# A change to a kernel

A Trainium2 kernel in raw Bass for eight cores. Each change is traced through the code before it is run; then its result is given, and at the end why.

## The inputs

From the reference program:

~~~python
kernel_name = 'mk_seq_preln_d1_jaxref_1024_9a1183'
def setup_inputs(seed: int = 0):
    np.random.seed(seed)
    _w = jnp.asarray
    def _L0_attn_setup():
        import jax, jax.numpy as jnp
        import numpy as np
        SCALE = 1024 ** (-0.5)
        key = jax.random.key(seed)
        ks = jax.random.split(key, 5)
        b, s, d = (4, 4096, 1024)
        x = jax.random.normal(ks[0], (b, s, d), dtype=jnp.float32)
        w_std = (2.0 / (d + d)) ** 0.5
        Wq = jax.random.normal(ks[1], (d, d), dtype=jnp.float32) * w_std
        Wk = jax.random.normal(ks[2], (d, d), dtype=jnp.float32) * w_std
        Wv = jax.random.normal(ks[3], (d, d), dtype=jnp.float32) * w_std
        Wr = jax.random.normal(ks[4], (d, d), dtype=jnp.float32) * w_std
        return {'x': x, 'Wq': Wq, 'Wk': Wk, 'Wv': Wv, 'Wr': Wr}
    _L0_attn_in = _L0_attn_setup()
    def _L0_ffn_setup():
        import jax, jax.numpy as jnp
        import numpy as np
        DIM = 1024
        MOE_INTER = 1024
        SHARED_INTER = 1024
        N_EXPERTS = 6
        TOP_K = 2
        ROUTE_SCALE = 1.0
        B, S = (8, 4096)
        STD = 0.02 / np.sqrt(DIM)
        STD_I = 0.02 / np.sqrt(MOE_INTER)
        key = jax.random.key(seed)
        ks = jax.random.split(key, 10)
        inp = {'x': jax.random.normal(ks[0], (B, S, DIM), dtype=jnp.float32), 'gate_w': jax.random.normal(ks[1], (N_EXPERTS, DIM), dtype=jnp.float32) * STD, 'gate_b': jnp.zeros((N_EXPERTS,), dtype=jnp.float32), 'ew1': jax.random.normal(ks[2], (N_EXPERTS, MOE_INTER, DIM), dtype=jnp.float32) * STD, 'ew2': jax.random.normal(ks[3], (N_EXPERTS, DIM, MOE_INTER), dtype=jnp.float32) * STD_I, 'ew3': jax.random.normal(ks[4], (N_EXPERTS, MOE_INTER, DIM), dtype=jnp.float32) * STD, 'fc1': jax.random.normal(ks[5], (SHARED_INTER, DIM), dtype=jnp.float32) * STD, 'fc2': jax.random.normal(ks[6], (SHARED_INTER, DIM), dtype=jnp.float32) * STD, 'fc3': jax.random.normal(ks[7], (DIM, SHARED_INTER), dtype=jnp.float32) * STD_I}
        return inp
    _L0_ffn_in = _L0_ffn_setup()
    _d = {
        "L0_attn_x": _L0_attn_in["x"],
        "L0_attn_Wq": _L0_attn_in["Wq"],
        "L0_attn_Wk": _L0_attn_in["Wk"],
        "L0_attn_Wv": _L0_attn_in["Wv"],
        "L0_attn_Wr": _L0_attn_in["Wr"],
        "L0_ffn_gate_w": _L0_ffn_in["gate_w"],
        "L0_ffn_gate_b": _L0_ffn_in["gate_b"],
        "L0_ffn_ew1": _L0_ffn_in["ew1"],
        "L0_ffn_ew2": _L0_ffn_in["ew2"],
        "L0_ffn_ew3": _L0_ffn_in["ew3"],
        "L0_ffn_fc1": _L0_ffn_in["fc1"],
        "L0_ffn_fc2": _L0_ffn_in["fc2"],
        "L0_ffn_fc3": _L0_ffn_in["fc3"],
    }
    _x0 = _d["L0_attn_x"]
    _d["L0_attn_x"] = jax.random.normal(jax.random.fold_in(jax.random.key(seed), 1), (8, 4096, 1024), dtype=_x0.dtype)
    del _x0
    return _d
~~~

## The kernel

This version passes the check below. Parts that the changes do not touch are left out, as marked.

~~~python
import numpy as np
import ml_dtypes
from contextlib import ExitStack
import concourse.bass as bass
import concourse.mybir as mybir
from concourse.bass_utils import run_bass_kernel_spmd
F32 = mybir.dt.float32
BF16 = mybir.dt.bfloat16
I32 = mybir.dt.int32
U32 = mybir.dt.uint32
AX = mybir.AxisListType.X
OP = mybir.AluOpType
AF = mybir.ActivationFunctionType
DM = 1024
NC_K = DM // 128
NE = 6
S = 4096
NT = S // 128
NSLAB = NT // 4
# ... lines 20 to 27 stand in the diff
C_IOTA = 4
C_REV = C_IOTA + 194
C_EB = C_REV + 6
C_N = C_EB + 6
def build_program():
    nc = bass.Bass("TRN2", target_bir_lowering=False)
    x_in = nc.dram_tensor("x", [S, DM], F32, kind="ExternalInput").ap()
    xt_in = nc.dram_tensor("xt", [NT, 128, DM], F32, kind="ExternalInput").ap()
    wq_in = nc.dram_tensor("wq", [DM, DM], F32, kind="ExternalInput").ap()
    wk_in = nc.dram_tensor("wk", [DM, DM], F32, kind="ExternalInput").ap()
    wvt_in = nc.dram_tensor("wvt", [DM, DM], F32, kind="ExternalInput").ap()
    wr_in = nc.dram_tensor("wr", [DM, DM], F32, kind="ExternalInput").ap()
    gwt_in = nc.dram_tensor("gwt", [DM, 8], F32, kind="ExternalInput").ap()
    gbt_in = nc.dram_tensor("gbt", [128, NE], F32, kind="ExternalInput").ap()
    ew13_in = nc.dram_tensor("ew13", [NE * 128, 2 * NC_K * DM], F32,
                             kind="ExternalInput").ap()
    ew2_in = nc.dram_tensor("ew2", [NE * 128, NC_K * DM], F32,
                            kind="ExternalInput").ap()
    fc_in = [nc.dram_tensor(f"fc{i}t", [DM, DM], F32, kind="ExternalInput").ap()
# ... lines 47 to 52 left out
    out_hbm = nc.dram_tensor("out", [S + 128, DM], F32, kind="ExternalOutput").ap()
    rows_hbm = nc.dram_tensor("ln2_rows", [S + 128, DM], BF16, kind="Internal").ap()
    list_hbm = nc.dram_tensor("tok_list", [128 * LCOL, 2], F32, kind="Internal").ap()
    t13_hbm = nc.dram_tensor("ew13_bf", [NE * 128, 2 * NC_K * DM], BF16,
                             kind="Internal").ap()
    t2_hbm = nc.dram_tensor("ew2_bf", [NE * 128, NC_K * DM], BF16,
                            kind="Internal").ap()
    def wsrc(w):
        return w.rearrange("(c p) f -> p c f", p=128)
    es = ExitStack()
    with es:
        sb = lambda n, shp, dt: es.enter_context(nc.sbuf_tensor(n, shp, dt))
        sem = lambda n: es.enter_context(nc.semaphore(n))
        def overlay(specs):
            st = ExitStack()
            got = [st.enter_context(nc.sbuf_tensor(n, [128, w], dt))
                   for n, w, dt in specs]
            st.close()
            return got
# ... lines 72 to 75 left out
        gbt = sb("gbt_sb", [128, NE], F32)
        gw_bf = sb("gw_bf", [128, NC_K * 8], BF16)
        r32 = sb("r32", [128, NT], F32)
        rstd = sb("rstd", [128, NT], F32)
        cols = sb("cols", [128, 64], F32)
        gkf = sb("gkf", [128, 8], F32)
        rzc_t = [sb("rzc0", [128, 1], BF16), sb("rzc1", [128, 1], BF16)]
        ft0, ft1 = sb("ft0", [128, 72], F32), sb("ft1", [128, 72], F32)
        ft2, ft3 = sb("ft2", [128, 72], F32), sb("ft3", [128, 72], F32)
        widx, tidx = sb("widx", [128, 72], U32), sb("tidx", [128, 72], U32)
        tw, endc = sb("tw", [128, 72], F32), sb("endc", [128, 8], F32)
        nti, ntf = sb("nti", [128, 8], I32), sb("ntf", [128, 8], F32)
# ... lines 88 to 118 stand in the diff
            ("rzb0", 128, BF16), ("rzb1", 128, BF16), ("junk", DM, BF16)])
        hb, s0, s1, *ln2 = overlay(
            [("hb", 9 * 512, BF16), ("silu0", 512, F32), ("silu1", 512, F32)]
            + [(f"ln2_{i}", DM, BF16) for i in range(4)])
        _h, lg, th, pr, ea, eb, oh1, oh2, m4, posi, pay, adr, ohs, cx = overlay([
            ("h_pad", 9 * 512 + 2048, BF16), ("lg", NCOL, F32), ("th", NCOL, F32),
            ("pr", NCOL, F32), ("ea", NCOL, F32), ("eb", NCOL, F32), ("oh1", NCOL, F32),
            ("oh2", NCOL, F32), ("m4", 4 * NT, F32), ("posi", 6 * NT, I32),
            ("pay", 4 * NT, F32), ("adr", 2 * NT, U32), ("ohs", NCOL, BF16),
            ("cx", NCOL + NE, BF16)])
        ht0, ht1, ht2, _h2, sR, g0, g1, g2, gt0, gt1 = overlay([
# ... lines 130 to 132 left out
        es.enter_context(nc.sbuf_tensor("region_w", [128, 11 * DM + 768], BF16))
        fc = [fc0, fc1, fc2]
        p_b, e_b, w_b, rzb = [p0, p1], [e0, e1], [w0, w1], [rzb0, rzb1]
        silu_b = [s0, s1]
        g_b, gt_b, ht_b = [g0, g1, g2], [gt0, gt1, gt2, gt3], [ht0, ht1, ht2]
        hr_b, y_b = [hr0, hr1], [yb0, yb1, yb2]
        w13 = [wA13, wB13, wC13]
        w2 = [wA2, wB2, wC2]
        v8 = lambda w: w[:].rearrange("p (c f) -> p c f", c=NC_K)
        wq_v, wk_v, wp_v, wvt_v, wr_v = v8(wq), v8(wk), v8(wp), v8(wvt), v8(wr)
        fc_v = [v8(w) for w in fc]
        xT_v = xT[:].rearrange("p (i c t) -> p i c t", i=NT, c=NC_K)
# ... lines 145 to 151 left out
        v6 = lambda b: b[:].rearrange("p (q e) -> p q e", e=NE)
# ... lines 153 to 167 left out
        Pm = [es.enter_context(nc.psum_tensor(f"P{i}", [128, DM], F32)) for i in range(3)]
        ph = ExitStack()
        GQ = ph.enter_context(nc.psum_tensor("GQ", [128, DM], F32))
        ph.close()
        ph = ExitStack()
        gkP = ph.enter_context(nc.psum_tensor("gkP", [128, 8], F32))
        ph.close()
        TB = es.enter_context(nc.psum_tensor("TB", [128, DM], BF16))
        pg = es.enter_context(nc.psum_tensor("pg", [128, 512], F32))
        hbank = lambda n: Pm[1 + n // 2][:, (n % 2) * 512:(n % 2 + 1) * 512]
        s_ident, s_tri, s_cst = sem("s_ident"), sem("s_tri"), sem("s_cst")
        s_gbt, s_gw, s_pay = sem("s_gbt"), sem("s_gw"), sem("s_pay")
        s_wq = [sem(f"s_wq{i}") for i in range(4)]
        s_wk, s_wv, s_wr = sem("s_wk"), sem("s_wv"), sem("s_wr")
        s_fc = [sem(f"s_fc{i}") for i in range(3)]
        s_xt = [sem(f"s_xt{i}") for i in range(11)]
        s_x = [sem(f"s_xrow{i}") for i in range(4)]
        s_zst, s_li, s_cv, s_lsc, s_ll = (sem("s_zst"), sem("s_li"), sem("s_cv"),
                                          sem("s_lsc"), sem("s_ll"))
        s_l2 = [sem(f"s_lrow{i}") for i in range(4)]
        s_w13 = [sem(f"s_wone{i}") for i in range(3)]
        s_w2 = [sem(f"s_wtwo{i}") for i in range(3)]
        s_g = [sem(f"s_g{i}") for i in range(3)]
        s_gt = [sem(f"s_gt{i}") for i in range(4)]
        s_ht = [sem(f"s_ht{i}") for i in range(3)]
        s_ys = sem("s_ys")
        s_vself, s_aself, s_gself = sem("s_vself"), sem("s_aself"), sem("s_gself")
        s_ones, s_zero = sem("s_ones"), sem("s_zero")
        s_wqc, s_wkc, s_cmk, s_pf = sem("s_wqc"), sem("s_wkc"), sem("s_cmk"), sem("s_pf")
        s_mv, s_sum, s_nm, s_r32 = sem("s_mv"), sem("s_sum"), sem("s_nm"), sem("s_r32")
        s_nb, s_exp, s_rz, s_rzb = sem("s_nb"), sem("s_exp"), sem("s_rz"), sem("s_rzb")
        s_gqb, s_rzc, s_wk2 = sem("s_gqb"), sem("s_rzc"), sem("s_wk2")
        s_vsum, s_nmv, s_wvc = sem("s_vsum"), sem("s_nmv"), sem("s_wvc")
        s_gkf, s_wrs, s_fe, s_rstd = sem("s_gkf"), sem("s_wrs"), sem("s_fe"), sem("s_rstd")
        s_x1, s_mv2, s_nb2, s_norm = sem("s_x1"), sem("s_mv2"), sem("s_nb2"), sem("s_norm")
        s_evt, s_silu, s_hb, s_ye = sem("s_evt"), sem("s_silu"), sem("s_hb"), sem("s_ye")
        s_lg, s_th, s_oh, s_pos = sem("s_lg"), sem("s_th"), sem("s_oh"), sem("s_pos")
        s_tab, s_sel = sem("s_tab"), sem("s_sel")
        s_rsilu, s_hrow, s_yev = sem("s_rsilu"), sem("s_hrow"), sem("s_yev")
        t_cm, t_q, t_gq, t_k, t_gk = (sem("t_cm"), sem("t_q"), sem("t_gq"), sem("t_k"),
                                      sem("t_gk"))
        t_f, t_r, t_tr, t_g, t_rank, t_cnt = (sem("t_f"), sem("t_r"), sem("t_tr"),
                                              sem("t_g"), sem("t_rank"), sem("t_cnt"))
        t_h1, t_h3, t_y = sem("t_h1"), sem("t_h3"), sem("t_y")
        t_r1, t_r3, t_ry = sem("t_r1"), sem("t_r3"), sem("t_ry")
        CMK_AT = 20
        uq = lambda i: 1 + i if i < CMK_AT else 2 + i
        UCMK = 1 + CMK_AT
        uk = lambda j: NT + 2 + j
# ... lines 217 to 225 stand in the diff
        tile_of = lambda n: FIRST[ORDER[n]] + step_of[n]
        with nc.Block() as block:
            @block.sync
            def _(y):
                y.dma_start(out=cst[:], in_=cst_in).then_inc(s_cst, 16)
                for i in range(4):
                    y.dma_start(out=xr[i][:], in_=x_in[i*128:(i+1)*128, :]
                                ).then_inc(s_x[i], 16)
                y.dma_start(out=ident[:], in_=ident_in).then_inc(s_ident, 16)
                y.dma_start(out=tri[:], in_=tri_in).then_inc(s_tri, 16)
                y.dma_start(out=gbt[:], in_=gbt_in).then_inc(s_gbt, 16)
                for i in range(4, NT):
                    y.wait_ge(s_r32, i - 3)
# ... lines 239 to 241 left out
                y.dma_start(out=out_hbm[S:S + 128, :], in_=zero[:]).then_inc(s_zst, 16)
# ... lines 243 to 245 left out
                            in_=list_in.rearrange("(p n) two -> p (n two)", p=128)
                            ).then_inc(s_li, 16)
                def x_load(n):
                    if n >= NX:
                        y.wait_ge(s_os[n % NX], 16 * (n // NX))
                        y.wait_ge(s_norm, n - NX + 1)
                    y.dma_start(out=xs[n % NX][:], in_=x_in[n*128:(n+1)*128, :]
                                ).then_inc(s_sl[n % NX], 16)
                def row_store(n):
# ... lines 255 to 278 stand in the diff
                        x_load(n + NX - 2)
# ... lines 280 to 293 stand in the diff
                    y.wait_ge(s_hrow, n + 1)
                    if n >= 3:
                        y.wait_ge(t_ry, n - 2)
                    else:
                        y.wait_ge(t_y, 8 * NSLAB)
                    y.dma_start_transpose(out=ht_v[n % 3], in_=hr_b[n % 2][:]
                                          ).then_inc(s_ht[n % 3], 16)
                for s in range(NSLAB):
                    if s == 4:
                        y.wait_ge(s_lsc, 16 * 2 * NT)
                        y.dma_start(
                            out=lst[:],
                            in_=list_hbm.rearrange("(p n) two -> p (n two)", p=128)
                            ).then_inc(s_ll, 16)
# ... lines 308 to 320 stand in the diff
                        g_turn(n + 3)
                    h_turn(n)
            @block.gpsimd
            def _(g):
                g.dma_start(out=gw_v[:, :, 0:8],
                            in_=gwt_in.rearrange("(c p) f -> p c f", p=128)
                            ).then_inc(s_gw, 16)
                for k in range(4):
                    g.dma_start(out=wq_v[:, 2*k:2*k+2, :],
                                in_=wsrc(wq_in)[:, 2*k:2*k+2, :]).then_inc(s_wq[k], 16)
# ... lines 331 to 355 left out
                g.dma_start(out=wk[:], in_=wsrc(wk_in)).then_inc(s_wk, 16)
# ... lines 357 to 359 left out
                for i in range(NT):
# ... lines 361 to 370 left out
                    if CMK_AT < i <= CMK_AT + 8:
                        c = i - CMK_AT - 1
                        g.wait_ge(s_cmk, 1)
                        g.tensor_tensor(out=wk_v[:, c, :], in0=wk_v[:, c, :], in1=cmk[:],
                                        op=OP.subtract).then_inc(s_wkc, 1)
                    if i == 22:
                        g.dma_start(out=wvt[:], in_=wsrc(wvt_in)).then_inc(s_wv, 16)
                    if i == 26:
                        g.dma_start(out=wr[:], in_=wsrc(wr_in)).then_inc(s_wr, 16)
# ... lines 380 to 394 stand in the diff
                        g.wait_ge(t_gk, j - 1)
                    g.tensor_tensor(out=w_b[j % 2][:], in0=p_b[j % 2][:],
                                    in1=e_b[j % 2][:], op=OP.mult).then_inc(s_wk2, 1)
                    c = (j - 6) // 3
                    if (j - 6) % 3 or not 0 <= c < NC_K:
                        continue
                    g.wait_ge(s_vsum, c + 1)
# ... lines 402 to 408 stand in the diff
                    p = n % 3
                    g.wait_ge(s_mv2, n + 1)
                    if n >= 3:
                        g.wait_ge(s_norm, n - 2)
                    k = step(g.tensor_scalar(out=vtmp, in0=mv[p][:, 1:2],
                                             scalar1=1e-5, scalar2=1.0, op0=OP.add,
                                             op1=OP.mult))
                    g.wait_ge(s_gself, k)
                    k = step(g.tensor_tensor(out=r2[p], in0=vtmp, in1=neghalf,
                                             op=OP.pow))
                    g.wait_ge(s_gself, k)
                    g.tensor_scalar(out=nb2[p], in0=mv[p][:, 0:1], scalar1=r2[p],
# ... lines 421 to 437 stand in the diff
                    g.indirect_dma_start(
# ... lines 439 to 444 stand in the diff
                    g.indirect_dma_start(
                        out=w13[k][:], out_offset=None, in_=t13_hbm,
                        in_offset=bass.IndirectOffsetOnAxis(ap=widx[:, i:i+1], axis=0),
                        bounds_check=last_row, oob_is_err=False
                        ).then_inc(s_w13[k], 16)
                def load2(n):
                    k, i = ORDER[n], tile_of(n)
                    g.indirect_dma_start(
                        out=w2[k][:], out_offset=None, in_=t2_hbm,
                        in_offset=bass.IndirectOffsetOnAxis(ap=widx[:, i:i+1], axis=0),
                        bounds_check=last_row, oob_is_err=False
                        ).then_inc(s_w2[k], 16)
                later = lambda n: next((m for m in range(n + 1, NTILE)
                                        if ORDER[m] == ORDER[n]), None)
# ... lines 459 to 461 left out
                    if n >= 3:
                        g.wait_ge(s_gt[(n - 3) % 4], 16 * ((n - 3) // 4 + 1))
                    g.indirect_dma_start(
                        out=g_b[n % 3][:], out_offset=None, in_=rows_hbm,
                        in_offset=bass.IndirectOffsetOnAxis(ap=tidx[:, t:t+1], axis=0)
                        ).then_inc(s_g[n % 3], 16)
                def y_scatter(n):
                    t = tile_of(n)
                    g.wait_ge(s_yev, n + 1)
# ... lines 471 to 478 stand in the diff
                        in_=y_b[n % 3][:], in_offset=None, compute_op=OP.add
# ... lines 480 to 503 stand in the diff
                        g_rows(n + 5)
                    if later(n) is not None:
                        g.wait_ge(t_r3, n + 1)
                        load13(later(n))
                    if n >= 2 and later(n - 2) is not None:
                        g.wait_ge(t_ry, n - 1)
                        load2(later(n - 2))
                    if n >= 3:
                        y_scatter(n - 3)
                for n in range(NTILE - 3, NTILE):
                    y_scatter(n)
                g.wait_ge(s_ys, 16 * NTILE)
            @block.tensor
            def _(t):
# ... lines 518 to 534 left out
                for i in range(NT):
# ... lines 536 to 549 left out
                    for c in range(NC_K):
                        if i == 0:
                            t.wait_ge(s_wqc, c + 1)
                        for h in range(2):
                            ins = t.matmul(Pm[u % 3][:, h*512:(h+1)*512],
                                           xT_v[:, i, c, :],
# ... lines 556 to 571 left out
                for j in range(NT):
                    u = uk(j)
                    t.wait_ge(s_pf, u - 2)
                    for h in range(2):
                        for c in range(NC_K):
                            ins = t.matmul(Pm[u % 3][:, h*512:(h+1)*512],
                                           xT_v[:, j, c, :],
# ... lines 579 to 592 left out
                for c in range(NC_K):
                    t.wait_ge(s_wrs, c + 1)
                    for n in range(4):
# ... lines 596 to 598 left out
                        if c == NC_K - 1:
                            ins.then_inc(t_f, 1)
                for n in range(4, 16):
                    if n >= 6:
                        t.wait_ge(s_fe, n - 5)
# ... lines 604 to 607 left out
                    ins.then_inc(t_f, 1)
                def r_mm(n):
                    if n >= 3:
                        t.wait_ge(s_x1, n - 2)
                    for h in range(2):
                        for c in range(NC_K):
                            if n == 0 and h == 0:
                                t.wait_ge(s_fe, max(12, 2 * c + 2))
                            ins = t.matmul(rbank(n)[:, h*512:(h+1)*512], xT_v[:, n, c, :],
# ... lines 617 to 619 left out
                def turn(n):
                    t.wait_ge(s_norm, n + 1)
# ... lines 622 to 630 left out
                def gate(n):
# ... lines 632 to 634 left out
                    for c in range(NC_K):
                        ins = t.matmul(pg[:, NE*n:NE*n+NE], xT_v[:, n, c, :],
                                       gw_v[:, c, 0:NE],
# ... lines 638 to 643 left out
                    if n >= 3:
                        gate(n - 3)
                def h_mm(s, j):
                    m = 8 * s + j
                    if m == 0:
                        t.wait_ge(s_fc[0], 16)
                        t.wait_ge(s_fc[1], 16)
                    if m < 2:
                        t.wait_ge(s_x1, NT - 2 + m)
                    else:
# ... lines 654 to 660 stand in the diff
                        t.wait_ge(s_hb, m - 1)
# ... lines 662 to 668 stand in the diff
                    t.wait_ge(s_hb, 8 * s + 8)
                    if s == 0:
                        t.wait_ge(s_fc[2], 16)
                        t.wait_ge(s_x1, NT)
                    for k in range(8):
                        tt, h = k // 2, k % 2
                        if 8 * s + k >= 2:
                            t.wait_ge(s_ye, 8 * s + k - 1)
                        for j in range(NC_K):
                            ins = t.matmul(Pm[0][:, h*512:(h+1)*512],
                                           chunk(s, j)[:, tt*128:(tt+1)*128],
                                           fc_v[2][:, j, h*512:(h+1)*512],
                                           start=(j == 0), stop=(j == NC_K - 1))
                        ins.then_inc(t_y, 1)
                def layer1(n):
                    k = ORDER[n]
                    t.wait_ge(s_gt[n % 4], 16 * (n // 4 + 1))
                    t.wait_ge(s_w13[k], 16 * (step_of[n] + 1))
                    for m in range(2):
                        if n == 0:
                            t.wait_ge(s_hb, 8 * NSLAB - 1 + m)
# ... lines 690 to 698 left out
                def layer2(n):
                    k = ORDER[n]
                    t.wait_ge(s_ht[n % 3], 16 * (n // 3 + 1))
                    t.wait_ge(s_w2[k], 16 * (step_of[n] + 1))
                    if n == 0:
                        t.wait_ge(s_ye, 8 * NSLAB)
                    else:
                        t.wait_ge(s_yev, n)
                    for h in range(2):
                        for j in range(NC_K):
                            ins = t.matmul(Pm[0][:, h*512:(h+1)*512],
                                           ht_v[n % 3][:, j, :],
                                           w2_v[k][:, j, h*512:(h+1)*512],
                                           start=(j == 0), stop=(j == NC_K - 1))
                    ins.then_inc(t_ry, 1)
                for s in range(NSLAB):
                    for j in range(NC_K):
# ... lines 716 to 721 left out
                        if s == 1 and j == 1:
                            t.wait_ge(s_oh, 1)
                            t.wait_ge(s_tri, 16)
                            t.matmul(pg[:, 192:384], tri[:], ohs[:], start=True, stop=False)
                            t.matmul(pg[:, 192:384], ones_bf[:], cx[:, 0:NCOL],
                                     start=False, stop=True)
                            t.matmul(pg[:, 384:390], ones_bf[:], cx[:, NCOL:NCOL+NE],
                                     start=True, stop=True).then_inc(t_rank, 1)
                        if s > 0 and j == 0:
                            y_mm(s - 1)
# ... lines 732 to 739 stand in the diff
            @block.vector
            def _(v):
                own = [0]
                def step(ins):
                    own[0] += 1
                    ins.then_inc(s_vself, 1)
                    return own[0]
                def chain(ins):
                    v.wait_ge(s_vself, step(ins))
# ... lines 749 to 754 left out
                def ln1_stats(i):
                    v.wait_ge(s_x[i % 4], 16 * (i // 4 + 1))
                    if i >= 3:
                        v.wait_ge(s_r32, i - 2)
# ... lines 759 to 778 left out
                for i in range(NT):
# ... lines 780 to 786 left out
                    v.wait_ge(s_r32, i + 1)
# ... lines 788 to 837 left out
                for n in range(16):
                    a, h = n // 2, n % 2
                    v.wait_ge(t_f, n + 1)
                    v.tensor_tensor(out=wp_v[:, a, h*512:(h+1)*512],
                                    in0=Pm[(n // 2) % 3][:, h*512:(h+1)*512],
                                    in1=wq_v[:, a, h*512:(h+1)*512], op=OP.add
                                    ).then_inc(s_fe, 1)
                v.wait_ge(s_rstd, 1)
                def x1_stats(n):
                    xb = xs[n % NX]
                    v.wait_ge(s_sl[n % NX], 16 * (n // NX + 1))
                    v.wait_ge(t_r, n + 1)
                    v.scalar_tensor_tensor(out=xb[:], in0=rbank(n)[:],
                                           scalar=rstd[:, n:n+1], in1=xb[:],
                                           op0=OP.mult, op1=OP.add).then_inc(s_x1, 1)
                    v.wait_ge(s_x1, n + 1)
# ... lines 854 to 856 left out
                tiles = lambda ap: ap.unsqueeze(2).to_broadcast([128, NT, NE])
                experts = lambda ap: ap.unsqueeze(1).to_broadcast([128, NT, NE])
                def route_a():
# ... lines 860 to 863 left out
                    v.tensor_tensor(out=v6(lg), in0=pg[:, 0:NCOL].rearrange(
                        "p (q e) -> p q e", e=NE), in1=experts(gbt[:]), op=OP.add
                        ).then_inc(s_lg, 1)
                def first_of(src, top, hot):
# ... lines 868 to 871 left out
                    chain(v.tensor_tensor(out=v6(eb), in0=v6(ea),
                                          in1=experts(cst[:, C_REV:C_REV+NE]),
# ... lines 874 to 877 left out
                def route_b():
                    v.wait_ge(s_th, 1)
                    chain(v.tensor_scalar(out=pr[:], in0=th[:], scalar1=0.5, scalar2=0.5,
                                          op0=OP.mult, op1=OP.add))
                    first_of(pr, 0, oh1)
                def route_c():
                    chain(v.scalar_tensor_tensor(out=pr[:], in0=oh1[:], scalar=-4.0,
                                                 in1=pr[:], op0=OP.mult, op1=OP.add))
                    first_of(pr, NT, oh2)
                def route_d():
                    chain(v.tensor_tensor(out=ea[:], in0=oh1[:], in1=oh2[:], op=OP.add))
                    chain(v.tensor_copy(out=ohs[:], in_=ea[:]))
                    a, b = ea, eb
                    for d in (1, 2, 4, 8, 16):
                        w = NE * d
                        v.tensor_copy(out=b[:, 0:w], in_=a[:, 0:w])
                        chain(v.tensor_tensor(out=b[:, w:NCOL], in0=a[:, w:NCOL],
                                              in1=a[:, 0:NCOL-w], op=OP.add))
                        a, b = b, a
                    chain(v.memset(cx[:, 0:NE], 0.0))
                    v.tensor_copy(out=cx[:, NE:NCOL+NE], in_=a[:]).then_inc(s_oh, 1)
                    chain(v.scalar_tensor_tensor(out=m4[:, 2*NT:3*NT], in0=m4[:, 0:NT],
                                                 scalar=1e-8, in1=m4[:, NT:2*NT],
                                                 op0=OP.add, op1=OP.add))
# ... lines 902 to 907 left out
                def place():
                    v.wait_ge(t_rank, 1)
                    v.wait_ge(s_oh, 1)
                    chain(v.tensor_tensor(out=v6(ea), in0=pg[:, NCOL:2*NCOL].rearrange(
                        "p (q e) -> p q e", e=NE),
                        in1=experts(cst[:, C_EB:C_EB+NE]), op=OP.add))
# ... lines 914 to 923 left out
                    v.scalar_tensor_tensor(out=adr[:], in0=posi[:, 2*NT:4*NT],
                                           scalar=float(LCOL), in1=posi[:, 4*NT:6*NT],
                                           op0=OP.mult, op1=OP.add).then_inc(s_pos, 1)
                iota = lambda n: cst[:, C_IOTA:C_IOTA + n]
                def tables_a():
                    chain(v.tensor_scalar(out=nti[:, 0:6], in0=pg[:, 384:390], scalar1=127.0,
                                          scalar2=None, op0=OP.add))
# ... lines 931 to 934 left out
                    for e in range(1, NE):
                        chain(v.tensor_tensor(out=endc[:, e:e+1], in0=endc[:, e-1:e],
                                              in1=ntf[:, e:e+1], op=OP.add))
                def tables_b():
# ... lines 939 to 943 left out
                    for e in range(1, NE):
                        v.scalar_tensor_tensor(out=ft0[:], in0=iota(72),
                                               scalar=endc[:, e:e+1], in1=ft0[:],
                                               op0=OP.is_ge, op1=OP.add)
# ... lines 948 to 953 left out
                def tables_c():
                    chain(v.scalar_tensor_tensor(out=ft2[:], in0=ft0[:], scalar=float(NT),
                                                 in1=iota(72), op0=OP.mult, op1=OP.add))
# ... lines 957 to 961 left out
                    chain(v.tensor_scalar(out=ft0[:], in0=ft0[:], scalar1=float(NE - 1),
# ... lines 963 to 965 left out
                    for i in FIRST[1:]:
                        v.memset(ft1[:, i:i+1], 1.0)
                    chain(v.tensor_scalar(out=ft3[:], in0=ft0[:], scalar1=128.0,
                                          scalar2=ccol(C_P4096), op0=OP.mult, op1=OP.add))
                    v.scalar_tensor_tensor(out=widx[:], in0=ft1[:], scalar=-4096.0,
                                           in1=ft3[:], op0=OP.mult, op1=OP.add
# ... lines 972 to 984 left out
                                                 op1=OP.mult, accum_out=self_[:, 0:1]))
                    v.tensor_copy(out=tidx[:, i:i+1], in_=self_[:, 0:1]
                                  ).then_inc(s_sel, 1)
                def h_mult(s, j):
                    v.wait_ge(s_silu, 8 * s + j + 1)
                    v.wait_ge(t_h3, 8 * s + j + 1)
                    if 8 * s + j >= 9:
                        v.wait_ge(t_y, 8 * ((8 * s + j - 9) // 8 + 1))
                    v.tensor_tensor(out=chunk(s, j), in0=silu_b[j % 2][:],
# ... lines 994 to 1006 stand in the diff
                    v.wait_ge(t_r3, n + 1)
                    if n >= 2:
                        v.wait_ge(s_ht[(n - 2) % 3], 16 * ((n - 2) // 3 + 1))
                    v.tensor_tensor(out=hr_b[n % 2][:], in0=sR[:], in1=Pm[2][:],
                                    op=OP.mult).then_inc(s_hrow, 1)
                n_sel = [0]
                def next_select(s):
                    if s >= 5:
                        select(n_sel[0])
# ... lines 1016 to 1018 left out
                for s in range(NSLAB):
# ... lines 1020 to 1033 left out
                for k in range(8):
                    y_add(NSLAB - 1, k)
                    next_select(NSLAB - 1)
                for n in range(1, NTILE):
                    hr_mult(n)
                    if n_sel[0] < NTILE:
                        next_select(NSLAB)
            @block.scalar
            def _(s_):
# ... lines 1043 to 1049 left out
                def root(n, src, scale):
                    if n:
                        s_.wait_ge(s_r32, n)
                    chain(s_.activation(out=lnv, in_=src, func=AF.Ln, bias=ccol(C_EPS),
                                        scale=scale))
                    s_.activation(out=r32[:, n:n+1], in_=lnv, func=AF.Exp,
                                  bias=ccol(C_NL32), scale=-0.5).then_inc(s_r32, 1)
# ... lines 1057 to 1115 left out
                def norm(n):
# ... lines 1117 to 1121 left out
                    s_.activation(out=ln2[n % 4][:], in_=xs[n % NX][:], func=AF.Identity,
                                  bias=nb2[p], scale=r2[p]).then_inc(s_norm, 1)
# ... lines 1124 to 1143 left out
                for s in range(NSLAB):
# ... lines 1145 to 1157 left out
                for n in range(NTILE):
# ... lines 1159 to 1161 left out
                    else:
                        s_.wait_ge(s_hb, 8 * NSLAB)
# ... lines 1164 to 1167 left out
                y_scale(NTILE - 2)
                y_scale(NTILE - 1)
# ... lines 1170 to 1175 left out
def make_in_maps(L0_attn_x, L0_attn_Wq, L0_attn_Wk, L0_attn_Wv, L0_attn_Wr,
# ... lines 1177 to 1183 left out
    gbt = np.tile(f32(L0_ffn_gate_b).reshape(1, NE), (128, 1))
    blocked = lambda a: T2(a).reshape(NE, NC_K, 128, DM).transpose(0, 2, 1, 3)
# ... lines 1186 to 1192 left out
    cst[:, C_REV:C_REV + NE] = NE - np.arange(NE)
    cst[:, C_EB:C_EB + NE] = np.arange(NE) * S
# ... lines 1195 to 1199 left out
    shared = {"wq": f32(L0_attn_Wq), "wk": f32(L0_attn_Wk),
              "wvt": T2(L0_attn_Wv), "wr": f32(L0_attn_Wr),
              "gwt": gwt, "gbt": np.ascontiguousarray(gbt),
              "ew13": np.ascontiguousarray(ew13.reshape(NE * 128, 2 * NC_K * DM)),
              "ew2": np.ascontiguousarray(
                  blocked(L0_ffn_ew2).reshape(NE * 128, NC_K * DM)),
# ... lines 1206 to 1221 left out
~~~

## The check

Each version is built for the chip and then run in the instruction-level simulator with its race detector on. The run must end, and the outputs must be finite and agree with the reference within bounds. A version can fail by a data race, a semaphore race, a deadlock, NaN or inf, wrong values, a read of memory that it has not written, or a refusal by the build. The simulator fills memory that was never written with NaN and refuses most reads of bytes that still belong to an earlier tile.

## Change 1, to the kernel above

~~~diff
--- before.py
+++ after.py
@@ -20,8 +20,10 @@
 NTILE = 2 * NT + NE - 1
 NX = 12
 NCOL = NT * NE
-ORDER = [0, 1] * 3 + [0, 1, 2] * 17 + [0, 2] * 6
-FIRST = [0, 26, 46]
+ORDER = [0, 0, 1, 0, 1] + [0, 1, 2] * 20 + [2, 0, 2, 2]
+FIRST = [0, 24, 46]
+SLABS = [5, 6, 7, 4, 3, 2, 1, 0]
+KEPT = 12
 LCOL = NE * NT + 1
 LN32 = float(np.log(32.0))
 C_EPS, C_NL32, C_P4096 = 0, 1, 2
@@ -88,31 +90,32 @@
         selj, self_ = sb("selj", [128, LCOL], F32), sb("self", [128, 2], F32)
         lst = sb("lst", [128, 2 * LCOL], F32)
         xT = overlay([("xT", NT * DM, BF16)])[0]
-        wB13, wB2, yb0, yb1, yb2, hr0, hr1 = overlay([
-            ("wB13", 2 * NC_K * DM, BF16), ("wB2", NC_K * DM, BF16),
+        yb0, yb1, yb2, hr0, hr1, wB13, wB2 = overlay([
             ("yb0", DM, F32), ("yb1", DM, F32), ("yb2", DM, F32),
-            ("hr0", DM, BF16), ("hr1", DM, BF16)])
+            ("hr0", DM, BF16), ("hr1", DM, BF16),
+            ("wB13", 2 * NC_K * DM, BF16), ("wB2", NC_K * DM, BF16)])
         es.enter_context(nc.sbuf_tensor("region_x", [128, NT * DM], BF16))
-        wq, wk = overlay([("wq_sb", NC_K * DM, BF16), ("wk_sb", NC_K * DM, BF16)])
-        fc0, wp = overlay([("fc0", NC_K * DM, BF16), ("wp", NC_K * DM, BF16)])
-        _a, *ys = overlay([("a_pad", NC_K * DM, BF16)]
-                          + [(f"ys{i}", DM, F32) for i in range(4)])
+        wq = overlay([("wq_sb", NC_K * DM, BF16)])[0]
+        xsA = overlay([(f"xs{i}", DM, F32) for i in range(8, NX)])
+        wA2 = overlay([("wA2", NC_K * DM, BF16)])[0]
+        es.enter_context(nc.sbuf_tensor("region_a", [128, NC_K * DM], BF16))
+        wk = overlay([("wk_sb", NC_K * DM, BF16)])[0]
+        wp = overlay([("wp", NC_K * DM, BF16)])[0]
+        ys = overlay([(f"ys{i}", DM, F32) for i in range(4)])
+        gt2, gt3 = overlay([("gt2", DM, BF16), ("gt3", DM, BF16)])
+        es.enter_context(nc.sbuf_tensor("region_b", [128, NC_K * DM], BF16))
+        wvt, wr = overlay([("wvt_sb", NC_K * DM, BF16), ("wr_sb", NC_K * DM, BF16)])
+        fc2, fc1 = overlay([("fc2", NC_K * DM, BF16), ("fc1", NC_K * DM, BF16)])
         wC13 = overlay([("wC13", 2 * NC_K * DM, BF16)])[0]
-        es.enter_context(nc.sbuf_tensor("region_ab", [128, 2 * NC_K * DM], BF16))
-        wvt = overlay([("wvt_sb", NC_K * DM, BF16)])[0]
-        fc2 = overlay([("fc2", NC_K * DM, BF16)])[0]
-        gt2, gt3 = overlay([("gt2", DM, BF16), ("gt3", DM, BF16)])
-        es.enter_context(nc.sbuf_tensor("region_c", [128, NC_K * DM], BF16))
-        wr = overlay([("wr_sb", NC_K * DM, BF16)])[0]
-        fc1 = overlay([("fc1", NC_K * DM, BF16)])[0]
-        wC2 = overlay([("wC2", NC_K * DM, BF16)])[0]
-        es.enter_context(nc.sbuf_tensor("region_d", [128, NC_K * DM], BF16))
+        es.enter_context(nc.sbuf_tensor("region_cd", [128, 2 * NC_K * DM], BF16))
         *xr, cmk, cmq, zero, ones_d = overlay([(f"xr{i}", DM, F32) for i in range(4)] + [
             ("cmk", DM, F32), ("cmq", DM, BF16), ("zero", DM, F32),
             ("ones_d", 128, BF16)])
-        xs = overlay([(f"xs{i}", DM, F32) for i in range(NX)])
-        wA13, wA2 = overlay([("wA13", 2 * NC_K * DM, BF16), ("wA2", NC_K * DM, BF16)])
+        fc0, *xsF = overlay([("fc0", NC_K * DM, BF16)]
+                            + [(f"xs{i}", DM, F32) for i in range(8)])
+        wC2, wA13 = overlay([("wC2", NC_K * DM, BF16), ("wA13", 2 * NC_K * DM, BF16)])
         es.enter_context(nc.sbuf_tensor("region_f", [128, 3 * NC_K * DM], BF16))
+        xs = xsF + xsA
         p0, p1, gqb, e0, e1, w0, w1, rzb0, rzb1, junk = overlay([
             ("p0", DM, F32), ("p1", DM, F32), ("gqb", DM, F32),
             ("e0", DM, BF16), ("e1", DM, BF16), ("w0", DM, BF16), ("w1", DM, BF16),
@@ -217,9 +220,15 @@
         NU = 2 * NT + 2
         xt_sem = lambda i: s_xt[i] if i < 4 else s_xt[3 + i // 4]
         s_sl = [sem(f"s_sl{i}") for i in range(NX)]
-        s_os = [sem(f"s_os{i}") for i in range(NX)]
-        s_yl = [sem(f"s_yl{i}") for i in range(4)]
-        s_of = [sem(f"s_of{i}") for i in range(4)]
+        s_os = [sem(f"s_os{i}") for i in range(NX + 4)]
+        s_yl = [sem(f"s_yl{i}") for i in range(8)]
+        tile_at = [4 * s + t for s in SLABS for t in range(4)]
+        yslot = [tile_at[p] % NX for p in range(KEPT)] + [
+            k for lo in (NX, 8, NX, 8, NX) for k in range(lo, lo + 4)]
+        ybuf = lambda p: (xs + ys)[yslot[p]]
+        x1_stores = lambda k: len(range(k, NT - KEPT, NX)) if k < NX else 0
+        y_stores = lambda k, p: x1_stores(k) + yslot[:p].count(k)
+        loads = lambda p: yslot[KEPT:p].count(yslot[p])
         rbank = lambda n: Pm[(n + 2) % 3]
         chunk = lambda s, j: hb_v[:, (8 * s + j) % 9, :]
         step_of = [ORDER[:n].count(k) for n, k in enumerate(ORDER)]
@@ -255,24 +264,29 @@
                     y.wait_ge(s_norm, n + 1)
                     y.dma_start(out=rows_hbm[n*128:(n+1)*128, :], in_=ln2[n % 4][:]
                                 ).then_inc(s_l2[n % 4], 16)
-                def y_load(i):
+                def y_load(p):
+                    i, k = tile_at[p], yslot[p]
                     y.wait_ge(s_os[i % NX], 16 * (i // NX + 1))
-                    if i >= 4:
-                        y.wait_ge(s_of[i % 4], 16 * (i // 4))
+                    if k in yslot[:p]:
+                        y.wait_ge(s_os[k], 16 * y_stores(k, p))
                     else:
                         y.wait_ge(t_r, NT)
-                    y.dma_start(out=ys[i % 4][:], in_=out_hbm[i*128:(i+1)*128, :]
-                                ).then_inc(s_yl[i % 4], 16)
+                    y.dma_start(out=ybuf(p)[:], in_=out_hbm[i*128:(i+1)*128, :]
+                                ).then_inc(s_yl[k - 8], 16)
                 y.wait_ge(s_zst, 32)
                 y.wait_ge(s_r32, NT)
                 y.wait_ge(s_wqc, NC_K)
                 y.wait_ge(s_wkc, NC_K)
-                for n in range(NX):
+                for n in range(8):
+                    x_load(n)
+                y.wait_ge(s_fe, 16)
+                for n in range(8, NX):
                     x_load(n)
                 for n in range(NT):
-                    y.wait_ge(s_x1, n + 1)
-                    y.dma_start(out=out_hbm[n*128:(n+1)*128, :], in_=xs[n % NX][:]
-                                ).then_inc(s_os[n % NX], 16)
+                    if n < NT - KEPT:
+                        y.wait_ge(s_x1, n + 1)
+                        y.dma_start(out=out_hbm[n*128:(n+1)*128, :], in_=xs[n % NX][:]
+                                    ).then_inc(s_os[n % NX], 16)
                     if n > 0:
                         row_store(n - 1)
                     if n >= 2 and n + NX - 2 < NT:
@@ -280,14 +294,14 @@
                 row_store(NT - 1)
                 y.wait_ge(t_g, NT)
                 y.dma_start(out=pay[:], in_=pay_in).then_inc(s_pay, 16)
-                for i in range(4):
-                    y_load(i)
+                for p in range(KEPT, KEPT + 4):
+                    y_load(p)
                 def g_turn(n):
                     y.wait_ge(s_g[n % 3], 16 * (n // 3 + 1))
                     if n >= 4:
                         y.wait_ge(t_r3, n - 3)
                     elif n >= 2:
-                        y.wait_ge(t_y, 8 * NSLAB)
+                        y.wait_ge(s_os[NX], 16 * y_stores(NX, NT))
                     y.dma_start_transpose(out=gt_v[n % 4], in_=g_b[n % 3][:]
                                           ).then_inc(s_gt[n % 4], 16)
                 def h_turn(n):
@@ -308,13 +322,15 @@
                     if s == NSLAB - 1:
                         g_turn(0)
                         g_turn(1)
-                    for tt in range(4):
-                        i = 4 * s + tt
-                        y.wait_ge(s_ye, 2 * i + 2)
-                        y.dma_start(out=out_hbm[i*128:(i+1)*128, :], in_=ys[tt][:]
-                                    ).then_inc(s_of[tt], 16)
-                        if 4 <= i + 3 < NT:
-                            y_load(i + 3)
+                    for p in range(4 * s, 4 * s + 4):
+                        i, k = tile_at[p], yslot[p]
+                        y.wait_ge(s_ye, 2 * p + 2)
+                        y.dma_start(out=out_hbm[i*128:(i+1)*128, :], in_=ybuf(p)[:]
+                                    ).then_inc(s_os[k], 16)
+                        for m in {3: (16, 17), 5: (18, 19), 17: (20, 21), 18: (22, 23),
+                                  21: (24, 25), 22: (26, 27), 25: (28, 29),
+                                  27: (30, 31)}.get(p, ()):
+                            y_load(m)
                 g_turn(2)
                 for n in range(NTILE):
                     if n + 3 < NTILE:
@@ -380,15 +396,17 @@
                 def copy13(e):
                     g.dma_start(
                         out=t13_hbm[e*128:(e+1)*128, :].rearrange(
-                            "p (k f) -> (p k) f", f=2 * DM),
+                            "p (k f) -> (p k) f", f=DM // 2),
                         in_=ew13_in[e*128:(e+1)*128, :].rearrange(
-                            "p (k f) -> (p k) f", f=2 * DM)).then_inc(s_cv, 16)
+                            "p (k f) -> (p k) f", f=DM // 2)).then_inc(s_cv, 16)
                 def copy2(e):
                     g.dma_start(
                         out=t2_hbm[e*128:(e+1)*128, :].rearrange(
-                            "p (k f) -> (p k) f", f=2 * DM),
+                            "p (k f) -> (p k) f", f=DM // 2),
                         in_=ew2_in[e*128:(e+1)*128, :].rearrange(
-                            "p (k f) -> (p k) f", f=2 * DM)).then_inc(s_cv, 16)
+                            "p (k f) -> (p k) f", f=DM // 2)).then_inc(s_cv, 16)
+                g.wait_ge(s_r32, NT)
+                g.dma_start(out=fc[0][:], in_=wsrc(fc_in[0])).then_inc(s_fc[0], 16)
                 for j in range(NT):
                     g.wait_ge(s_exp, NT + j + 1)
                     if j >= 2:
@@ -402,7 +420,7 @@
                     g.tensor_scalar(out=nm[c % 3], in0=sm[c % 3], scalar1=-1.0 / DM,
                                     scalar2=1.0, op0=OP.mult, op1=OP.mult
                                     ).then_inc(s_nmv, 1)
-                    if c < 4:
+                    if c < 3:
                         copy13(c)
                 g.memset(neghalf, -0.5).then_inc(s_nmv, 1)
                 def ln2_scale(n):
@@ -421,17 +439,13 @@
                                     scalar2=-1.0, op0=OP.mult, op1=OP.mult
                                     ).then_inc(s_nb2, 1)
                 g.wait_ge(s_nmv, NC_K + 1)
-                g.wait_ge(t_f, 16)
-                g.dma_start(out=fc[1][:], in_=wsrc(fc_in[1])).then_inc(s_fc[1], 16)
-                g.wait_ge(s_fe, 16)
-                g.dma_start(out=fc[0][:], in_=wsrc(fc_in[0])).then_inc(s_fc[0], 16)
-                g.dma_start(out=fc[2][:], in_=wsrc(fc_in[2])).then_inc(s_fc[2], 16)
                 for n in range(NT):
                     ln2_scale(n)
-                copy13(4)
-                copy13(5)
-                for e in range(NE):
-                    copy2(e)
+                    if n == 3:
+                        g.dma_start(out=fc[1][:], in_=wsrc(fc_in[1])).then_inc(s_fc[1], 16)
+                    if n == 14:
+                        g.dma_start(out=fc[2][:], in_=wsrc(fc_in[2])).then_inc(s_fc[2], 16)
+                copy13(3)
                 g.wait_ge(s_pos, 1)
                 g.wait_ge(s_li, 16)
                 for c in range(2 * NT):
@@ -439,6 +453,13 @@
                         out=list_hbm, out_offset=bass.IndirectOffsetOnAxis(
                             ap=adr[:, c:c+1], axis=0),
                         in_=pay_v[:, c, :], in_offset=None).then_inc(s_lsc, 16)
+                    if c in (11, 31):
+                        copy13(4 + c // 31)
+                    if c in (47, 63):
+                        copy2(c // 63)
+                for e in range(2, NE):
+                    g.wait_ge(s_cv, 16 * (NE + e - 1))
+                    copy2(e)
                 last_row = g.to_reg(NE * 128 - 1)
                 def load13(n):
                     k, i = ORDER[n], tile_of(n)
@@ -471,8 +492,8 @@
                     if n > 0:
                         g.wait_ge(s_ys, 16 * n)
                     else:
-                        for k in range(4):
-                            g.wait_ge(s_of[k], 16 * NSLAB)
+                        for k in range(NX + 4):
+                            g.wait_ge(s_os[k], 16 * y_stores(k, NT))
                     g.indirect_dma_start(
                         out=out_hbm, out_offset=bass.IndirectOffsetOnAxis(
                             ap=tidx[:, t:t+1], axis=0),
@@ -480,24 +501,24 @@
                         ).then_inc(s_ys, 16)
                 g.wait_ge(s_cv, 16 * 2 * NE)
                 g.wait_ge(s_tab, 1)
-                g.wait_ge(s_norm, NT)
-                for k in range(NX):
-                    g.wait_ge(s_os[k], 16 * len(range(k, NT, NX)))
+                for k in range(8):
+                    g.wait_ge(s_os[k], 16 * y_stores(k, NT))
                 load13(0)
-                load2(0)
                 for p in range(4):
                     g.wait_ge(s_l2[p], 16 * (NT // 4))
                 for n in range(3):
                     g_rows(n)
                 g.wait_ge(t_h3, 48)
-                load13(1)
-                load2(1)
+                load13(ORDER.index(1))
+                load2(ORDER.index(1))
+                for k in range(8, NX):
+                    g.wait_ge(s_os[k], 16 * y_stores(k, NT))
+                load2(0)
                 for n in range(3, 5):
                     g_rows(n)
                 g.wait_ge(t_h3, 8 * NSLAB)
                 load2(ORDER.index(2))
-                for k in range(4):
-                    g.wait_ge(s_of[k], 16 * NSLAB)
+                g.wait_ge(t_y, 8 * NSLAB)
                 load13(ORDER.index(2))
                 for n in range(NTILE):
                     if n + 5 < NTILE:
@@ -654,7 +675,7 @@
                         t.wait_ge(s_silu, m - 1)
                     for c in range(NC_K):
                         ins = t.matmul(hbank(2 * (j % 2)), fc_v[0][:, c, j*128:(j+1)*128],
-                                       xT_v[:, 4*s:4*s+4, c, :],
+                                       xT_v[:, 4*SLABS[s]:4*SLABS[s]+4, c, :],
                                        start=(c == 0), stop=(c == NC_K - 1))
                     ins.then_inc(t_h1, 1)
                     if m >= 2:
@@ -662,7 +683,7 @@
                     for c in range(NC_K):
                         ins = t.matmul(hbank(2 * (j % 2) + 1),
                                        fc_v[1][:, c, j*128:(j+1)*128],
-                                       xT_v[:, 4*s:4*s+4, c, :],
+                                       xT_v[:, 4*SLABS[s]:4*SLABS[s]+4, c, :],
                                        start=(c == 0), stop=(c == NC_K - 1))
                     ins.then_inc(t_h3, 1)
                 def y_mm(s):
@@ -732,8 +753,10 @@
                 layer1(0)
                 y_mm(NSLAB - 1)
                 for n in range(1, NTILE):
+                    if n == NTILE - 1:
+                        layer2(n - 2)
                     layer1(n)
-                    if n >= 2:
+                    if 2 <= n < NTILE - 1:
                         layer2(n - 2)
                 layer2(NTILE - 2)
                 layer2(NTILE - 1)
@@ -994,13 +1017,13 @@
                                     in1=hbank(2 * (j % 2) + 1), op=OP.mult
                                     ).then_inc(s_hb, 1)
                 def y_add(s, k):
-                    tt, h = k // 2, k % 2
-                    if h == 0:
-                        v.wait_ge(s_yl[tt], 16 * (s + 1))
+                    p, h = 4 * s + k // 2, k % 2
+                    if h == 0 and p >= KEPT:
+                        v.wait_ge(s_yl[yslot[p] - 8], 16 * (loads(p) + 1))
                     v.wait_ge(t_y, 8 * s + k + 1)
-                    v.tensor_tensor(out=ys[tt][:, h*512:(h+1)*512],
+                    v.tensor_tensor(out=ybuf(p)[:, h*512:(h+1)*512],
                                     in0=Pm[0][:, h*512:(h+1)*512],
-                                    in1=ys[tt][:, h*512:(h+1)*512], op=OP.add
+                                    in1=ybuf(p)[:, h*512:(h+1)*512], op=OP.add
                                     ).then_inc(s_ye, 1)
                 def hr_mult(n):
                     v.wait_ge(s_rsilu, n + 1)
~~~

### Trace

1. Hunks in order.
 - `ORDER`, `FIRST`, `SLABS`, `KEPT`: tile order of the routed experts, slab order, twelve x1 tiles kept on chip.
 - SBUF overlays: regions a, b, cd and f replace ab, c, d and f. xs8..11 move to a, ys and gt2/gt3 to b, fc0 and wC2 to f, and region_x is reordered.
 - Semaphores: `s_os` grows to 16, `s_yl` to 8, `s_of` goes; `yslot`, `ybuf`, `y_stores` and `loads` are new.
 - Sync: `y_load` by position, x loads split by `s_fe`, x1 stores only for n < 20, `g_turn` guard, y stores into `s_os`.
 - GpSimd: copy shapes and times, fc loads moved, throttle on `s_cv`, new prologue waits.
 - TensorE: `SLABS` in `h_mm`, tail order of layer2.
 - VectorE: `y_add` on `ybuf(p)`.

2. Counts of `ORDER`: 5 + 60 + 4 = 69 = NTILE (64 + 6 - 1). Expert buffer 0 has 3 + 20 + 1 = 24 tiles, buffer 1 has 2 + 20 = 22, buffer 2 has 20 + 3 = 23. `FIRST = [0, 24, 46]` gives ranges of 24, 22 and 23. They agree.

3. Space in KiB per partition: a 16, b 16, cd 32, f 48 make 112; formerly 32 + 16 + 16 + 48 = 112. region_x: 12 + 4 + 32 + 16 = 64, which is xT's size. No growth.

4. Does loading wB13/wB2 hit live xT? Tile i of xT lies at 2i KiB. wB13 spans 16..48 (tiles 8..23) and wB2 48..64 (tiles 24..31). `g.wait_ge(t_h3, 48)` means six slabs, 5, 6, 7, 4, 3, 2, are read: tiles 8..31. The new slab order fits the new layout.

5. Slots: `tile_at` starts 20..23, 24..27, 28..31, so the first twelve `yslot` values are 8..11, 0..7; then 12..15, 8..11, 12..15, 8..11, 12..15. `x1_stores` is 2 for slots 0..7 (tiles 0 and 12, for example) and 1 for 8..11. Is any x_load starved by the missing x1 stores? x_load(31) wants `s_os[7]` at 32, from tiles 7 and 19, both stored. x_load(20) wants `s_os[8]` at 16, from tile 8.

6. y loads: p=12 takes ys0 after `t_r` NT, when wp's readers are done. p=16 wants `s_os[8]` at 16*(1+1)=32, the p=0 store, issued before the call at p=3. p=24 wants 48, the p=16 store, before the call at p=21. p=31 wants `s_os[15]` at 32, the p=23 store, before p=27. `s_yl` counts: p=12, 20, 28 wait 16, 32, 48 on one semaphore, each load after the previous store. No starvation.

7. In-place `y_add` on kept tiles: could it precede norm's read of xs? `t_y` 1 follows TensorE's `t.wait_ge(s_norm, n + 1)` for every turn, so the readers are done.

8. Overlaid loads.
 - xs8..11 over wq: `y.wait_ge(s_fe, 16)` follows the last VectorE read of wq.
 - fc0 over xr: `g.wait_ge(s_r32, NT)`, the same counter that gates xr reuse.
 - fc1 over wr: ln2_scale(3) waits `s_mv2` 4, after VectorE waited `t_f` 16.
 - wA13 over xs0..7: `s_os[k]` at 48, all three stores.
 - wA2 over xs8..11: `s_os` at 64, the stores p=24..27, which sync issues in s=6.
 - wC2 over fc0: `t_h3` 64. wC13 over fc2/fc1: `t_y` 64.
 - gt2/gt3 fill exactly ys0's 4 KiB; `s_os[NX]` at 48 is the p=28 store.

9. Throttle: before `copy2(2)`, six copy13 and two copy2 are issued, 128 increments possible, and `g.wait_ge(s_cv, 16 * (NE + e - 1))` asks 112. Can different increments meet it? The Trainium skill, under why a DMA increments its semaphore by 16, says DMAs sharing a semaphore fill each other's counts, and so an intermediate value does not say which landed. The data is still guarded by the full `s_cv` wait of 192 before load13(0). Whether the detector objects to this pacing wait remains possible rather than settled.

10. First trips of the routed loop. ORDER[0]=ORDER[1]=0, so load13(1) at n=0 waits `t_r3` 1. TensorE gives that in layer1(0), then y_mm, then layer1(1). The prologue's `t_y` 64 is met by that y_mm without needing the loop. At n=2, load13(4) waits `t_r3` 3, then load2(1) waits `t_ry` 1 from layer2(0), which TensorE runs after layer1(2); load2(0) is in the prologue. layer2(1) follows layer1(3), whose weights were loaded at n=1. Progress holds.

11. Tail. Indices 62..68 hold 0, 1, 2, 2, 0, 2, 2. The first-layer loads: n=64 loads 65, n=65 loads 67, n=67 loads 68 after `t_r3` 68. The second-layer loads come from `if n >= 2 and later(n - 2) is not None` with n at most 68, so predecessors end at 66. n=66 loads later(64)=65; n=67 loads later(65)=67; n=68 asks later(66), buffer 0, which is None.

12. Who issues load2(68)? Its predecessor is 67, so n would have to be 69, outside `for n in range(NTILE)`. After the loop come only `y_scatter(n)` for the last three and the `s_ys` wait. The prologue's load2 calls are ORDER.index(1)=2, 0 and ORDER.index(2)=7. The old tail `[0, 2] * 6` ended 0, 2, so later(66)=68 was served at n=68.

13. Count for buffer 2: one prologue load, plus predecessors 7, 10, ..., 64 (20) and 65: 22 loads, hence `s_w2[2]` ends at 352. layer2(68) waits 16*(step_of[68]+1) = 16*23 = 368. The new TensorE lines that run layer2(66) before layer1(68) do not change that. TensorE stops in layer2(68), `t_ry` never reaches 69, `s_yev` 69 never comes, and GpSimd stays in y_scatter(68).

14. Ranking: the missing load of w2 for tile 68 stalls every schedule. The partial `s_cv` wait comes earlier in time and could be reported as a semaphore race, but it is a pacing wait and less certain. The forecast is a hang at the last routed tile.

Verdict before the run: it deadlocks (chance of passing: 3 in 100).

### Result

The version failed with a semaphore race.

~~~text
SemaphoreRace: Pool (I-1486) waits for semaphore $133 s_cv >= 112, which can be met by Pool (I-1351) (incremented it to 64), Pool (I-1378) (incremented it to 80), Pool (I-1419) (incremented it to 96), Pool (I-1452) (incremented it to 112) and also by Pool (I-1378) (incremented it to 80), Pool (I-1419) (incremented it to 96), Pool (I-1452) (incremented it to 112), Pool (I-1485) (incremented it to 128): on hardware the wait may pass after either.
~~~

## Trying a fix

Step 9 raised this: the wait for `s_cv` >= 112 leaves one of eight issued copies (I-1485 included) uncounted. Counting all eight, 128 before `copy2(2)`, mends it and keeps the pacing. Steps 12 and 13 name the other fault, the missing `load2(68)`, mended here too.

~~~diff
--- before.py
+++ after.py
@@ -459,5 +459,5 @@
                         copy2(c // 63)
                 for e in range(2, NE):
-                    g.wait_ge(s_cv, 16 * (NE + e - 1))
+                    g.wait_ge(s_cv, 16 * (NE + e))
                     copy2(e)
                 last_row = g.to_reg(NE * 128 - 1)
@@ -532,4 +532,6 @@
                     if n >= 3:
                         y_scatter(n - 3)
+                g.wait_ge(t_ry, NTILE - 1)
+                load2(NTILE - 1)
                 for n in range(NTILE - 3, NTILE):
                     y_scatter(n)
~~~

Each pacing wait now needs every copy issued so far, and later copies are ordered behind it. The tail load follows layer2(67), which needs only `s_yev` 67; the scatter that frees its y buffer was issued inside the loop, so no cycle arises, and `s_w2[2]` reaches 368. No semaphore or space is added. A further race in the moved buffers or in left-out waits is the remaining risk. Chance of passing: 80 in 100.

The patched version passed the check.

The run confirms that the two hunks together pass; neither was tested alone, nor was the patched version run on a chip. The `s_cv` hunk cures the fault for the check but gives up the overlap of one copy with the next. "needs only `s_yev` 67" is false: `layer2(67)` also waits on `s_ht` and `s_w2`. That the scatter frees its y buffer guesses at left-out lines. `y_scatter(66)` could go before the new `t_ry` wait.

## Why change 1 failed

The message reports a wait that different sets of increments can meet. On `s_cv`, where every increment is the 16 of a copy in flight, an increment that a wait does not count is safe only when it is ordered after the wait, or after the increments that the wait counted. The copy `I-1485` is ordered after neither: it is issued before the wait, and nothing is ordered across the DMA engines over which the packets of the copies may be spread. Before the change the copies were issued without a pacing wait, and the only printed wait on `s_cv` asked the full 192. That wait still stands before any `load13` or `load2` reads the copies, and the copies write separate rows, so the race is an objection of the checker alone.

On a chip. Only the checker objects to this; by the code and the pages no harm to the result on a chip follows (not run).

The trace in hindsight. Steps 9 and 14 went wrong. Step 9 had the counts and the right skill passage, then left the race "possible rather than settled" because the data is guarded later. It assumed that a pacing wait might be excused. The printed lines sufficed: twelve copies share `s_cv`, and no `s_cv` wait is printed before e=2. Step 14 admitted that the wait comes earlier and still ranked it below the hang.

Steps 11 to 13 hold on recount: the tail leaves `w2` of tile 68 without a load. No run showed this hang, since the race was reported first; by the code it would hang a chip too. The patched version issues `load2(NTILE - 1)` once `layer2(67)` has released the buffer, which brings `s_w2[2]` to the 368 asked, so it does not have this fault.

To carry over. When a change adds a throttle wait on a semaphore shared by several DMAs in flight, compare its count with everything issued so far. With a smaller count, each increment left over must be ordered after the increments that the wait counts. If it is not, this checker reports a semaphore race even where a later full wait guards the data.
